# A change to a kernel

A Trainium2 kernel in Tile for eight cores. Each change is traced through the code before it is run; then its result is given, and at the end why.

## The inputs

From the reference program:

~~~python
kernel_name = 'mk_macaron_d1_jaxref_r8_ea3fe9'
_drawn_inputs = setup_float32
def setup_float32(seed: int=0):
    np.random.seed(seed)
    _w = jnp.asarray
    def _L0_attn_setup():
        import jax, jax.numpy as jnp
        import numpy as np
        import math
        WINDOW = 64
        N_HEAD = 16
        key = jax.random.key(0)
        ks = jax.random.split(key, 5)
        B, L, D = (2, 512, 128)
        s = 0.02
        return {'x': jax.random.normal(ks[0], (B, L, D), dtype=jnp.float32), 'Wq': jax.random.normal(ks[1], (D, D), dtype=jnp.float32) * s, 'bq': jnp.zeros((D,), jnp.float32), 'Wk': jax.random.normal(ks[2], (D, D), dtype=jnp.float32) * s, 'bk': jnp.zeros((D,), jnp.float32), 'Wv': jax.random.normal(ks[3], (D, D), dtype=jnp.float32) * s, 'bv': jnp.zeros((D,), jnp.float32), 'Wo': jax.random.normal(ks[4], (D, D), dtype=jnp.float32) * s, 'bo': jnp.zeros((D,), jnp.float32)}
    _L0_attn_in = _L0_attn_setup()
    def _L0_ffn_setup():
        import jax, jax.numpy as jnp
        import numpy as np
        B, L, D = (2, 128, 128)
        HID, E, K = (256, 8, 2)
        key = jax.random.key(0)
        ks = jax.random.split(key, 4)
        std = 0.02
        return {'x': jax.random.normal(ks[0], (B, L, D), dtype=jnp.float32), 'router_scale': jnp.ones((D,), dtype=jnp.float32), 'router_w': jax.random.normal(ks[1], (D, E), dtype=jnp.float32) * std, 'gating_w': jax.random.normal(ks[2], (E, 2, HID, D), dtype=jnp.float32) * std, 'linear_w': jax.random.normal(ks[3], (E, HID, D), dtype=jnp.float32) * std, 'per_expert_scale': jnp.ones((E,), dtype=jnp.float32)}
    _L0_ffn_in = _L0_ffn_setup()
    _d = {'L0_attn_x': _L0_attn_in['x'], 'L0_attn_Wq': _L0_attn_in['Wq'], 'L0_attn_bq': _L0_attn_in['bq'], 'L0_attn_Wk': _L0_attn_in['Wk'], 'L0_attn_bk': _L0_attn_in['bk'], 'L0_attn_Wv': _L0_attn_in['Wv'], 'L0_attn_bv': _L0_attn_in['bv'], 'L0_attn_Wo': _L0_attn_in['Wo'], 'L0_attn_bo': _L0_attn_in['bo'], 'L0_ffn_router_scale': _L0_ffn_in['router_scale'], 'L0_ffn_router_w': _L0_ffn_in['router_w'], 'L0_ffn_gating_w': _L0_ffn_in['gating_w'], 'L0_ffn_linear_w': _L0_ffn_in['linear_w'], 'L0_ffn_per_expert_scale': _L0_ffn_in['per_expert_scale']}
    _x0 = _d['L0_attn_x']
    _d['L0_attn_x'] = jax.random.normal(jax.random.fold_in(jax.random.key(0), 1), (16, 256, 128), dtype=_x0.dtype)
    del _x0
    return _d
def setup_float32(seed=0):
    import zlib
    import numpy as np
    out = dict(_drawn_inputs(seed))
    spreads = {'L0_attn_bq': (0.0, 0.8),
     'L0_attn_bk': (0.0, 0.8),
     'L0_attn_bv': (0.0, 0.381),
     'L0_attn_bo': (0.0, 0.1),
     'L0_ffn_router_scale': (1.0, 0.6),
     'L0_ffn_per_expert_scale': (1.0, 0.6)}
    factors = {'L0_attn_Wq': 8.0,
     'L0_attn_Wk': 8.0,
     'L0_attn_Wv': 8.0,
     'L0_ffn_router_w': 8.0,
     'L0_ffn_gating_w': 8.0,
     'L0_ffn_linear_w': 8.0}
    for name, (base, spread) in spreads.items():
        noise = np.random.default_rng([zlib.crc32(name.encode()), seed]).standard_normal(out[name].shape)
        drawn = base * np.exp(spread * noise) if base else spread * noise
        out[name] = jnp.asarray(drawn.astype(out[name].dtype))
    for name, factor in factors.items():
        out[name] = (out[name] * factor).astype(out[name].dtype)
    return out
def setup_inputs():
    return {k: jnp.asarray(v).astype(jnp.bfloat16) for k, v in setup_float32(0).items()}
~~~

## The kernel

This version passes the check below. Parts that the changes do not touch are left out, as marked.

~~~python
import math
import concourse.bass as bass
from concourse import mybir
from concourse.masks import make_identity
F32 = mybir.dt.float32
F32R = mybir.dt.float32r
F16 = mybir.dt.float16
BF16 = mybir.dt.bfloat16
ACT = mybir.ActivationFunctionType
OP = mybir.AluOpType
AX = mybir.AxisListType
NB = 2
TT = 2
D = 128
E = 8
H = 16
DH = 8
HID = 256
def input_shard_spec():
    return {"L0_attn_x": (("core_a", "core_b", "hbm"), None, None)}
def kernel(tc, ins, outs):
    nc = tc.nc
    with (
        tc.sbuf_pool(name="const", bufs=1) as cp,
        tc.sbuf_pool(name="work", bufs=2) as wp,
        tc.psum_pool(name="pg", bufs=2) as pg,
        tc.psum_pool(name="pm", bufs=2) as pm,
        tc.psum_pool(name="p1", bufs=1) as p1,
        tc.tile_pool(name="dram", bufs=1, space=bass.MemoryType.DRAM) as dp,
    ):
        Kernel(tc, nc, ins, outs, cp, wp, pg, pm, p1, dp).run()
ORDER = """
vo0 s32 mj mask one selm st23 ng0 st24 vo1 wr pw23 wt0 pw24 wa0 xn23 wd0 sh3 ~14 wt1 xn24 pes pt23 wd1 wa1
pt24 hi3 wt2 sh4 hi4 lo3 lo4 ~2 pl3 wa2 wd2 G0.2 lg3 mp3 pl4 ng2 ge0.2 H0.2 ng1 z3 lg4 th3 G0.0 mp4 z4
G0.4 c3 a10.2 th4 pc3 ge0.0 H0.0 c4 cT3 pc4 a10.0 G0.1 L2 ge0.4 W0 H0.4 cT4 L3 ge0.1 G0.3 L0 a10.4 D0.0
H0.1 A0 ge0.3 L1 H0.3 a10.1 G0.5 a10.3 wt3 ge0.5 A1 wd3 wa3 H0.5 D0.1 am0.1 am0.0 A2 G0.6 D0.2 am0.2 l0.0
ge0.6 am0.3 H0.6 a10.5 D0.3 l0.1 A3 W1 G0.7 am0.5 am0.4 l0.2 ge0.7 H0.7 a10.6 D1.0 l0.3 a10.7 G1.1 am0.6
l0.4 ge1.1 H1.1 am0.7 l0.5 a11.1 G1.2 l0.6 D1.1 ge1.2 H1.2 am1.1 D1.2 l0.7 a11.2 G1.4 yT0 D1.3 G1.7 am1.2
ge1.4 py0 ge1.7 H1.4 st10 x10 H1.7 a11.4 G1.6 pw10 G1.0 a11.7 ge1.6 am1.4 H1.6 xn10 ge1.0 H1.0 am1.7 pt10
a11.0 G1.3 xa0 A4 a11.6 am1.0 ge1.3 pq0 G1.5 q0 am1.6 H1.3 k0 A5 qe0 H1.5 ge1.5 kd0 A6 a11.3 l1.0 X0
S0.0.1 a11.5 l1.1 am1.3 pv0 mx0.0.2 l1.2 va0 S0.1.0 mx0.0.3 am1.5 ~4 l1.3 mx0.1.0 ~2 S0.1.1 l1.4 mx0.1.1
vd0 ~3 l1.5 mx0.1.3 S0.0.0 l1.6 mx0.1.2 ~3 l1.7 mx0.0.0 pm0.1 yT1 mT0.1 mx0.0.1 py1 P0.1.0 x11 st11 P0.1.1
ex0.1.1 pw11 pm0.0 ex0.1.0 xn11 mT0.0 ex0.1.3 ~13 pt11 P0.0.0 xa1 ex0.1.2 py2 pq1 ex0.0.1 st12 po0.1 q1 k1
P0.0.1 qe1 pw12 ex0.0.0 ro0.1 kd1 x12 ex0.0.2 xn12 ~7 S1.0.1 ex0.0.3 pt12 mx1.0.2 pot0.1 xa2 ~3 S1.0.0
oT0.1 mx1.0.3 pq2 pv2 q2 po0.0 mx1.0.0 va2 k2 qe2 ~6 pv1 ro0.0 S2.1.1 va1 mx1.0.1 ~2 pot0.0 vd1 oT0.0
mx2.1.2 ~8 pm1.0 S2.1.0 mT1.0 mx2.1.3 pwo0.0 ~3 pwo0.1 mx2.1.1 P1.0.0 mx2.1.0 ex1.0.0 x20 ~8 pm2.1 P1.0.1
st20 mT2.1 ex1.0.1 ex1.0.2 ~7 P2.1.0 pw20 ex1.0.3 ex2.1.1 sh0 xn20 ~6 po1.0 ex2.1.0 pt20 ro1.0 P2.1.1 xf0
pot1.0 hi0 ex2.1.2 ~7 J0.3 ex2.1.3 J0.1 pl0 oT1.0 Y0 ~1 po2.1 lg0 mp0 pwo1.0 z0 ro2.1 th0 x21 gl0.1 c0 ~17
pot2.1 st21 ~2 C0.0 oT2.1 gl0.3 ~1 pwo2.1 xs0.0 pw21 ~1 J0.0 x22 J0.7 sh1 xn21 gl0.0 C0.1 st22 K0.0 gl0.7
K0.1 a20.0 J0.4 cs0.1 J0.2 pw22 a20.1 pt21 gl0.4 n0.0 C0.3 sh2 gl0.2 xn22 J0.6 xs0.1 xf1 n0.1 gl0.6 xs0.3
pt22 K0.3 xf2 K0.2 hi1 kc0.3 J0.5 hi2 a20.2 pl2 C0.2 gl0.5 a20.3 K0.6 lg2 xs0.2 pl1 n0.2 kc0.6 K0.7 z2
J2.1 mp2 a20.6 a20.7 K0.4 th2 n0.3 gl2.1 c2 J2.0 a20.4 K0.5 gl2.0 C2.1 a20.5 J2.3 cs2.1 n0.4 lg1 J1.3
gl2.3 mp1 n0.5 xs2.1 C2.0 gl1.3 z1 n0.6 xs2.0 K2.3 th1 n0.7 kc2.3 c1 J2.2 F0 K2.0 gl2.2 C1.0 a22.3 a22.0
K2.2 J1.2 kc2.2 xs1.0 J1.0 K2.1 gl1.2 n2.0 a22.2 a22.1 C1.1 gl1.0 K1.0 J1.1 cs1.1 a21.0 n2.1 gl1.1 K1.1
xs1.1 n2.2 a21.1 ~3 n2.3 K1.2 F2 K1.3 a21.2 n1.0 a21.3 ~3 n1.1 ~3 n1.2 ~3 n1.3 F1
"""
OTHER = """
cT3 am0.0 am0.2 am0.5 am1.6 am1.7 xs0.1 a20.3 a20.6 xs1.1 xs2.1 a22.2 a22.3
""".split()
class Node:
    def __init__(self, name, eng, dur, reads, writes, fn, ready=0.0):
        self.name, self.eng, self.dur, self.fn, self.ready = name, eng, dur, fn, ready
        self.reads, self.writes = reads, writes
class Unit:
    def __init__(self, b, ts):
        self.b, self.ts, self.n = b, ts, len(ts)
        self.N = 128 * self.n
        self.base = 256 * b + 128 * ts[0]
        self.per = 2 // self.n
    def blocks(self, s):
        return [(e, k) for e in range(s * self.per, (s + 1) * self.per) for k in range(2)]
    @property
    def steps(self):
        return range(E // self.per)
class Kernel:
    def __init__(self, tc, nc, ins, outs, cp, wp, pg, pm, p1, dp=None):
        self.tc, self.nc, self.ins, self.outs = tc, nc, ins, outs
        self.cp, self.wp, self.pg, self.pm, self.p1, self.dp = cp, wp, pg, pm, p1, dp
        self.batches = [Unit(0, [0, 1]), Unit(1, [0, 1])]
        self.units = [Unit(0, [0, 1]), Unit(1, [0]), Unit(1, [1])]
        self.t = {}
        self.sum = None
    def misc(self, shape, dt=F32, name="misc"):
        return self.pm.tile(shape, dt, name=name, tag="misc")
    def loads(self):
        nc, cp, ins = self.nc, self.cp, self.ins
        x = ins["L0_attn_x"]
        self.xb = cp.tile([128, NB * TT, D], BF16, name="xb")
        nc.sync.dma_start(out=self.xb[:], in_=x[:, :, :].rearrange("b (t p) d -> p (b t) d", p=128))
        self.rwb = cp.tile([128, E], BF16, name="rwb")
        nc.scalar.dma_start(out=self.rwb[:], in_=ins["L0_ffn_router_w"][:, :])
        self.rsb = cp.tile([128, 1], BF16, name="rsb")
        nc.scalar.dma_start(out=self.rsb[:], in_=ins["L0_ffn_router_scale"].rearrange("(d o) -> d o", o=1))
        self.pesb = cp.tile([128, E], BF16, name="pesb")
        nc.scalar.dma_start(
            out=self.pesb[:],
            in_=ins["L0_ffn_per_expert_scale"].rearrange("(o e) -> o e", o=1).to_broadcast([128, E]),
        )
        self.gwn = cp.tile([128, 4 * E, D], BF16, name="gwn")
        gsrc = ins["L0_ffn_gating_w"].rearrange("e g (k p) d -> p (e g k) d", p=128)
        for i in range(4):
            nc.sync.dma_start(out=self.gwn[:, 8 * i:8 * i + 8, :], in_=gsrc[:, 8 * i:8 * i + 8, :])
        self.linb = cp.tile([128, 2 * E, D], BF16, name="linb")
        nc.sync.dma_start(out=self.linb[:], in_=ins["L0_ffn_linear_w"].rearrange("e (k p) d -> p (e k) d", p=128))
        self.wan = cp.tile([128, 4, D], BF16, name="wan")
        for i, n in enumerate(("Wq", "Wk", "Wv", "Wo")):
            nc.sync.dma_start(out=self.wan[:, i, :], in_=ins["L0_attn_" + n][:, :])
    def consts(self):
        nc, cp, ins = self.nc, self.cp, self.ins
        zero = self.zero = cp.tile([128, 512], BF16, name="zero")
        nc.vector.memset(zero[:], 0.0)
        warm = self.p1.tile([128, 512], F32, name="warm", tag="y")
        for i in range(9):
            nc.tensor.matmul(warm[:], zero[:, 0:128], zero[:])
        nc.scalar.preload_act_table(ACT.Gelu_apprx_tanh)
        self.idf = cp.tile([128, 128], F32, name="idf")
        make_identity(nc, self.idf[:])
        self.nhalf = cp.tile([128, NB * TT], F32, name="nhalf")
        nc.gpsimd.memset(self.nhalf[:], -0.5)
        self.idb = cp.tile([128, 128], BF16, name="idb")
        nc.vector.tensor_copy(self.idb[:], self.idf[:])
        self.idh = cp.tile([128, 128], F16, name="idh")
        nc.vector.tensor_copy(self.idh[:], self.idf[:])
    def bias_loads(self):
        nc, cp, ins = self.nc, self.cp, self.ins
        self.bcb = cp.tile([128, 3], BF16, name="bcb")
        for i, n in enumerate(("bq", "bk", "bv")):
            nc.sync.dma_start(out=self.bcb[:, i:i + 1], in_=ins["L0_attn_" + n].rearrange("(d o) -> d o", o=1))
        self.bo = cp.tile([1, D], BF16, name="bo")
        nc.sync.dma_start(out=self.bo[:], in_=ins["L0_attn_bo"].rearrange("(o d) -> o d", o=1))
    def const_nodes(self, node):
        nc, cp = self.nc, self.cp
        @node("wr", "DVE", .8, (), ["wr"], ready=12.0)
        def _():
            wr = self.wr = cp.tile([128, E], F32, name="wr")
            rs32 = cp.tile([128, 1], F32, name="rs32")
            nc.vector.tensor_copy(rs32[:], self.rsb[:])
            nc.vector.tensor_scalar(wr[:], self.rwb[:], rs32[:], 1.0 / math.sqrt(D), OP.mult, OP.mult)
            self.whl = cp.tile([128, 2, E], BF16, name="whl")
            nc.vector.tensor_copy(self.whl[:, 0, :], wr[:])
            nc.vector.tensor_sub(self.whl[:, 1, :], wr[:], self.whl[:, 0, :])
        @node("pes", "DVE", .08, (), ["pes"], ready=14.6)
        def _():
            self.pesq = cp.tile([128, E], F32, name="pesq")
            nc.vector.tensor_scalar(self.pesq[:], self.pesb[:], 0.25, None, OP.mult)
        @node("mj", "DVE", .2, (), ["mj"])
        def _():
            self.mj = cp.tile([128, 4], F32, name="mj")
            nc.vector.tensor_reduce(
                self.mj[:], self.idf[:].rearrange("p (g j r) -> p j g r", j=4, r=8), AX.XY, OP.add)
        @node("mask", "DVE", .2, ["mj"], ["mask"])
        def _():
            self.maskj = cp.tile([128, 4, 64], F16, name="maskj")
            nc.vector.tensor_copy(self.maskj[:], self.mj[:].unsqueeze(2).to_broadcast([128, 4, 64]))
        @node("s32", "DVE", .09, (), ["s32"])
        def _():
            self.s32 = cp.tile([128, 4], F32, name="s32")
            nc.vector.tensor_reduce(
                self.s32[:], self.idf[:].rearrange("p (g i) -> p i g", i=32)[:, 0:4, :], AX.X, OP.add)
        @node("selm", "Pool", .55, ["s32"], ["selm"])
        def _():
            self.selm = cp.tile([128, 4, 128], BF16, name="selm")
            nc.gpsimd.tensor_copy(self.selm[:], self.s32[:].unsqueeze(2).to_broadcast([128, 4, 128]))
        @node("one", "Pool", .22, (), ["one"])
        def _():
            self.bone = cp.tile([128, 64], F16, name="bone")
            nc.gpsimd.memset(self.bone[:], 1.0 / 32)
            self.one = cp.tile([1, 128], BF16, name="one")
            nc.gpsimd.memset(self.one[:], 1.0)
        for b in range(NB):
            @node(f"vo{b}", "Pool", .67, (), [f"vo{b}"])
            def _(b=b):
                v = self.vaug[b] = cp.tile([128, 4, H, 9], F16, name=f"vaug{b}")
                nc.gpsimd.memset(v[:], 1.0)
                nc.gpsimd.memset(v[64:128, 3, :, :], 0.0)
        for iu, u in enumerate(self.units):
            @node(f"ng{iu}", "Pool", .15 * u.n, (), [f"ng{iu}"])
            def _(u=u):
                u.negm = cp.tile([128, u.n, 4, 32], BF16, name=f"negm{u.base}")
                nc.gpsimd.memset(u.negm[:], 0.0)
    def attn_weights(self):
        nc, cp = self.nc, self.cp
        self.wop = cp.tile([128, 2, 2, 8, 8], BF16, name="wop")
# ... lines 184 to 195 left out
        self.wqkv = cp.tile([128, 3, 128], F32R, name="wqkv")
        nc.scalar.copy(self.wqkv[:], pt[:, 0:3, :])
        self.waT = cp.tile([128, 3, 128], F16, name="waT")
        nc.scalar.copy(self.waT[:], pt[:, 3:6, :])
        yield
        self.bcol = cp.tile([128, 3], F32, name="bcol")
        nc.vector.tensor_copy(self.bcol[:], self.bcb[:])
        self.bqs = cp.tile([128, 1], F32, name="bqs")
        nc.vector.tensor_scalar(self.bqs[:], self.bcol[:, 0:1], 1.0 / math.sqrt(DH), None, OP.mult)
        bvb = cp.tile([128, 128], F16, name="bvb")
        nc.vector.tensor_copy(bvb[:], self.bcol[:, 2:3].to_broadcast([128, 128]))
        yield
        pb = self.misc([128, 128], name="pb")
        nc.tensor.matmul(pb[:], bvb[:], self.waT[:, 2, :], start=True, stop=False)
        nc.tensor.matmul(pb[:], self.one[:], self.bo[:], start=False, stop=True)
        yield
        bias = cp.tile([128, 128], F32, name="bias")
        nc.scalar.copy(bias[:], pb[:])
        yield
        self.brow = cp.tile([128, 128], F16, name="brow")
        nc.gpsimd.tensor_copy(self.brow[:], bias[:])
        for r in (slice(32, 64), slice(96, 128)):
            nc.gpsimd.tensor_sub(self.brow[r], bias[r], self.brow[r])
        yield
    def gate_weights(self, node, i):
        nc, t = self.nc, self.t
        @node(f"wt{i}", "PE", .45, [], [f"g{i % 2}:ptg{i}"], ready=12.95 + 1.46 * i)
        def _():
            pt = t["ptg", i] = self.pg.tile([128, 8, 128], BF16, name="ptg", tag=f"g{i % 2}")
            for j in range(8):
                nc.tensor.transpose(pt[:, j, :], self.gwn[:, 8 * i + j, :], self.idb[:])
        @node(f"wa{i}", "ACT", .48, [f"g{i % 2}:ptg{i}"], [f"w{i}a"])
        def _():
            nc.scalar.copy(self.gwT[:, 8 * i:8 * i + 4, :], t["ptg", i][:, 0:4, :])
        act = f"wd{i}" in OTHER
        @node(f"wd{i}", "ACT" if act else "DVE", .48 if act else .33, [f"g{i % 2}:ptg{i}"], [f"w{i}b"])
        def _():
            (nc.scalar.copy if act else nc.vector.tensor_copy)(
                self.gwT[:, 8 * i + 4:8 * i + 8, :], t["ptg", i][:, 4:8, :])
    def keep_warm(self, n):
        if self.sum is None and "warm" not in self.t:
            self.t["warm"] = self.p1.tile([128, 512], F32, name="warm", tag="y")
        ap = self.t["warm"][:] if self.sum is None else self.sum
        while n:
            k = min(n, ap.shape[1] // 128)
            n -= k
            self.nc.tensor.matmul(ap[:, 0:128 * k], self.zero[:, 0:128], self.zero[:, 0:128 * k], start=self.sum is None,
                                  stop=self.sum is None, skip_group_check=True)
    def lin_weights(self, i):
        self.nc.gpsimd.tensor_copy(self.lin[:, 4 * i:4 * i + 4, :], self.linb[:, 4 * i:4 * i + 4, :])
    def transposed(self, xn, T):
        pt = self.misc([128, T * 128], name="pt")
        for t in range(T):
            self.nc.tensor.transpose(pt[:, 128 * t:128 * t + 128], xn[:, t, :], self.idf[:])
        return pt
    def nodes(self):
        nc, wp, pg, p1, t = self.nc, self.wp, self.pg, self.p1, self.t
        out = []
        def node(name, eng, dur, reads=(), writes=(), ready=0.0):
            def add(fn):
                out.append(Node(name, eng, dur, list(reads), list(writes), fn, ready))
                return fn
            return add
        U = self.units
        self.vaug = [None] * NB
        self.const_nodes(node)
        for i in range(4):
            self.gate_weights(node, i)
        for i in range(4):
            node(f"L{i}", "Pool", .55, [], [f"lin{i}"], ready=20.4)(lambda i=i: self.lin_weights(i))
        for i, (eng, dur, rd, wr) in enumerate((
                ("Pool", .46, [], ["wop"]), ("PE", .42, ["wop"], ["misc:ptw"]), ("ACT", .74, ["misc:ptw"], ["waT"]),
                ("DVE", .45, [], ["bcol"]), ("PE", .2, ["waT", "bcol", "one"], ["misc:pb"]),
                ("ACT", .16, ["misc:pb"], ["bias"]), ("Pool", 1.0, ["bias"], ["brow"]))):
            node(f"A{i}", eng, dur, rd, wr, ready=22.0 if i == 3 else 21.0)(lambda: next(self.A))
        for b, u in enumerate(self.batches):
            iu = 3 + b
            self.route_nodes(node, iu, u)
            @node(f"W{b}", "SP", 2.1, [f"cT{iu}"], [f"cd{b}"])
            def _(iu=iu):
                t["cd", iu] = self.dp.tile([E, 256], F32, name=f"cd{iu}")
                nc.sync.dma_start(out=t["cd", iu][:], in_=t["cT", iu][:])
            for p in range(E // 2):
                @node(f"D{b}.{p}", "SP", 1.3 if p else 3.5, [f"cbs{b}.{p - 1}" if p else f"cd{b}"], [f"cbs{b}.{p}"])
                def _(iu=iu, p=p):
                    c = t["cbs", iu, p] = wp.tile([128, 2, 256], F32, name=f"cbs{iu}{p}", bufs=1)
                    nc.sync.dma_start(out=c[:], in_=t["cd", iu][2 * p:2 * p + 2, :].rearrange(
                        "(o e) n -> o e n", o=1).to_broadcast([128, 2, 256]))
        for b, u in enumerate(self.batches):
            self.ffn1_nodes(node, b, u)
        for iu, u in enumerate(U):
# ... lines 287 to 293 left out
    def ffn1_nodes(self, node, iu, u):
        nc, wp, pg, p1, t = self.nc, self.wp, self.pg, self.p1, self.t
        shape = [128, 1, 2, u.N]
        for s in u.steps:
# ... lines 298 to 300 left out
            def gate(i, bl=bl, k=k):
                g = t[f"g{i}", k] = pg.tile([128, 2, u.N], F32, name=f"g{i}")
                for x, (e, kk) in enumerate(bl):
                    for n, h in enumerate((t["hi", 3 + iu], t["lo", 3 + iu])):
                        nc.tensor.matmul(g[:, x, :], self.gwT[:, 4 * e + 2 * i + kk, :], h[:],
                                         start=(n == 0), stop=(n == 1))
            node(f"G{k}", "PE", .53, ws + [f"hi{3 + iu}", f"lo{3 + iu}"], [f"g0:{k}"])(lambda gate=gate: gate(0))
            node(f"H{k}", "PE", .53, ws + [f"hi{3 + iu}", f"lo{3 + iu}"], [f"g1:{k}"])(lambda gate=gate: gate(1))
            @node(f"ge{k}", "ACT", .48, [f"g0:{k}"], [f"h:{k}"])
            def _(k=k):
                t["h", k] = wp.tile([128, 2, u.N], F32, name="h0", bufs=4)
                nc.scalar.activation(t["h", k][:], t["g0", k][:], ACT.Gelu_apprx_tanh)
            @node(f"a1{k}", "DVE", .6, [f"g1:{k}", f"h:{k}"], [f"a1:{k}"])
            def _(k=k):
                t["a1", k] = wp.tile([128, 2, u.N], F32, name="a1", bufs=8)
                nc.vector.tensor_tensor(t["a1", k][:], t["g1", k][:], t["h", k][:], OP.mult)
            dve = f"am{k}" in OTHER
            @node(f"am{k}", "DVE" if dve else "Pool", .6 if dve else 1.22,
                  [f"a1:{k}", f"cbs{iu}.{s // 2}"], [f"a:{k}"])
            def _(k=k, s=s, dve=dve):
                a = t["a", k] = wp.tile(shape, F32R, name="a", bufs=8)
                c = t["cbs", 3 + iu, s // 2][:, s % 2:s % 2 + 1, :]
                (nc.vector if dve else nc.gpsimd).tensor_tensor(
                    a[:], t["a1", k][:].rearrange("p (e k) n -> p e k n", k=2),
                    c.unsqueeze(2).to_broadcast(shape), OP.mult)
            @node(f"l{k}", "PE", .27,
                  [f"a:{k}"] + sorted({f"lin{e // 2}" for e, _ in bl}) + ([f"y:{iu}"] if s else []), [f"y:{iu}"])
            def _(k=k, s=s, bl=bl):
                if s == 0:
                    t["y", iu] = p1.tile([128, u.N], F32, name="y")
                    t.pop("warm", None)
                self.sum = t["y", iu][:] if s < E - 1 else None
                for x, (e, kk) in enumerate(bl):
                    w, a = self.lin[:, 2 * e + kk, :], t["a", k][:].rearrange("p e k n -> p (e k) n")[:, x, :]
                    nc.tensor.matmul(t["y", iu][:], w, a, start=(e == 0 and kk == 0), stop=False, skip_group_check=True)
                if s == E - 1:
                    for x in range(u.n):
                        nc.tensor.matmul(t["y", iu][:, 128 * x:128 * x + 128], self.xb[:, u.base // 128 + x, :], self.idb[:],
                                         start=False, stop=True, skip_group_check=True)
        @node(f"yT{iu}", "ACT", .26, [f"y:{iu}"], [f"yT{iu}"])
        def _():
            t["yT", iu] = wp.tile([128, u.N], F32, name=f"yT{iu}", bufs=1)
            nc.scalar.copy(t["yT", iu][:], t["y", iu][:])
        for i, v in enumerate(self.units):
            if v.b != u.b:
                continue
            @node(f"py{i}", "PE", .14 * v.n, [f"yT{iu}"], [f"misc:py{i}"])
            def _(i=i, v=v):
                t["py", i] = self.misc([128, v.n, D], name="py")
                for x in range(v.n):
                    c = 128 * (v.ts[0] + x)
                    nc.tensor.transpose(t["py", i][:, x, :], t["yT", iu][:, c:c + 128], self.idf[:])
            @node(f"x1{i}", "ACT", .26 if v.n == 2 else .16, [f"misc:py{i}", f"ve1{i}"], [f"x1{i}"])
            def _(i=i, v=v):
                t["x1", i] = wp.tile([128, v.n, D], F32, name=f"x1{i}", bufs=1)
                nc.scalar.copy(t["x1", i][:], t["py", i][:])
    def source(self, key, iu):
        return self.xb[:, 2 * iu - 6:2 * iu - 4, :] if iu > 2 else self.t["py" if key == "1" else "x2", iu]
    def norm_nodes(self, node, iu, u, key):
# ... lines 360 to 364 left out
        def _():
            x = self.source(key, iu)
            st = wp.tile([128, u.n, 6], F32, name="st" + k, bufs=1)
            mv = t["mv", k] = wp.tile([128, u.n, 2], F32, name="mv" + k, bufs=1)
            for i in range(u.n):
                nc.vector.bn_stats(st[:, i, :], x[:, i, :])
            for i in range(u.n):
                nc.vector.bn_aggr(mv[:, i, :], st[:, i, :])
            t["ve", k] = wp.tile([128, u.n], F32, name="ve" + k, bufs=1)
            nc.vector.tensor_scalar(t["ve", k][:], mv[:, :, 1], 1e-5, None, OP.add)
        @node(f"pw{k}", "Pool", .66 if two else .5, [f"ve{k}"], [f"rs{k}"])
        def _():
            t["rs", k] = wp.tile([128, u.n], F32, name="rs" + k, bufs=1)
            nc.gpsimd.tensor_tensor(t["rs", k][:], t["ve", k][:], self.nhalf[:, 0:u.n], OP.pow)
        @node(f"xn{k}", "DVE", .26 * u.n, [f"rs{k}"] + src + ([f"x1{iu}"] if key == "1" else []), [f"xn{k}"])
        def _():
            x, mv, rs = self.source(key, iu), t["mv", k], t["rs", k]
            xn = t["xn", k] = wp.tile([128, u.n, D], F32, name="xn" + k, bufs=1)
            for i in range(u.n):
                nc.vector.tensor_scalar(
                    xn[:, i, :], x[:, i, :], mv[:, i, 0:1], rs[:, i:i + 1], OP.subtract, OP.mult)
        @node(f"pt{k}", "PE", .22 * u.n, [f"xn{k}"], [f"misc:pt{k}"])
        def _():
            t["pt", k] = self.transposed(t["xn", k], u.n)
    def attn_nodes(self, node, iu, u):
        nc, wp, pg, p1, t = self.nc, self.wp, self.pg, self.p1, self.t
        self.norm_nodes(node, iu, u, "1")
        two, t0, b = u.n == 2, u.ts[0], u.b
        @node(f"xa{iu}", "ACT", .26 if two else .16, [f"misc:pt1{iu}"], [f"xa{iu}"])
        def _():
            if ("xaT", b) not in t:
                t["xaT", b] = wp.tile([128, TT * 128], F32R, name=f"xaT{b}", bufs=1)
                t["kT", b] = wp.tile([128, 64 + TT * 128], F16, name=f"kT{b}", bufs=1)
            nc.scalar.copy(t["xaT", b][:, 128 * t0:128 * t0 + u.N], t["pt", f"1{iu}"][:])
        xcols = slice(128 * t0, 128 * t0 + u.N)
        @node(f"pq{iu}", "PE", .4 if two else .3, [f"xa{iu}", "waT"], [f"misc:pq{iu}"])
        def _():
            t["pq", iu] = self.misc([128, 2, u.N], name="pq")
            for i in range(2):
                nc.tensor.matmul(t["pq", iu][:, i, :], self.wqkv[:, i, :], t["xaT", b][:, xcols])
        @node(f"q{iu}", "ACT", .36 if two else .25, [f"misc:pq{iu}", "bcol"], [f"q{iu}"])
        def _():
            t["q", iu] = wp.tile([128, u.N], F16, name=f"q{iu}", bufs=1)
            nc.scalar.activation(t["q", iu][:], t["pq", iu][:, 0, :], ACT.Identity, bias=self.bqs[:],
                                 scale=1.0 / math.sqrt(DH))
        @node(f"qe{iu}", "DVE", .6 if two else .33, [f"q{iu}", "mask"], [f"qe{iu}"])
        def _():
            qe = t["qe", iu] = wp.tile([128, 2 * u.n, 4, 64], F16, name=f"qe{iu}", bufs=1)
            shape = [128, 2 * u.n, 4, 64]
            nc.vector.tensor_tensor(
                qe[:], t["q", iu][:].rearrange("p (c n) -> p c n", n=64).unsqueeze(2).to_broadcast(shape),
                self.maskj[:].unsqueeze(1).to_broadcast(shape), OP.mult)
        @node(f"k{iu}", "ACT", .36 if two else .25, [f"misc:pq{iu}", "bcol"], [f"k{iu}"])
        def _():
            nc.scalar.activation(t["kT", b][:, 64 + 128 * t0:64 + 128 * t0 + u.N], t["pq", iu][:, 1, :],
                                 ACT.Identity, bias=self.bcol[:, 1:2])
# ... lines 421 to 429 left out
        def _():
            pv = t["pv", iu] = self.misc([128, w1 - w0, 128], name="pv")
            for w in range(w0, w1):
                nc.tensor.matmul(pv[:, w - w0, :], t["xaT", b][:, 64 * w:64 * w + 128], self.wqkv[:, 2, :])
        @node(f"va{iu}", "ACT", .16 + .1 * (w1 - w0 - 1), [f"misc:pv{iu}", f"vo{b}"], [f"va{iu}"])
        def _():
            nc.scalar.copy(va()[:, w0:w1, :, 0:8], t["pv", iu][:].rearrange("p w (h r) -> p w h r", r=8))
# ... lines 437 to 443 left out
        def keys(c, g):
            return t["kT", b][32 * g:32 * g + 32, 64 * c:64 * c + 128]
        def queries(c, g, j, n):
            return t["qe", iu][32 * g:32 * g + 32, c - 2 * t0, j:j + n, :].rearrange("p j q -> p (j q)")
        for tt in u.ts:
            for h in range(2):
                ks = [f"{iu}.{tt}.{g}" for g in (2 * h, 2 * h + 1)]
                @node(f"S{iu}.{tt}.{h}", "PE", .36, [f"qe{iu}"] + t[f"kdeps{iu}"], [f"g{1 - h}:S{k}" for k in ks])
                def _(tt=tt, h=h, ks=ks):
                    for k in ks:
                        t["S", k] = pg.tile([128, 2, 2, 128], F32, name="s", tag=f"g{1 - h}")
                    for c2 in range(2):
                        for jj in range(2):
                            for i, k in enumerate(ks):
                                g, c = 2 * h + i, 2 * tt + c2
                                nc.tensor.matmul(t["S", k][:, c2, jj, :], queries(c, g, 2 * jj, 2), keys(c, g))
                for i, k in enumerate(ks):
                    @node(f"mx{k}", "DVE", .6, [f"g{1 - h}:S{k}", f"ng{iu}"], [f"mx{k}"])
                    def _(tt=tt, g=2 * h + i, k=k):
                        nc.vector.tensor_reduce(
                            u.negm[:, tt - t0, g, 0:4], t["S", k][:].rearrange("p a b k -> p (a b) k"),
                            AX.X, OP.max, negate=True)
        for tt in u.ts:
            k = f"{iu}.{tt}"
            @node(f"pm{k}", "PE", .1, [f"mx{k}.{g}" for g in range(4)], [f"misc:pm{k}"])
            def _(tt=tt, k=k):
                t["pm", k] = self.misc([128, 128], BF16, name="pmx")
                nc.tensor.transpose(t["pm", k][:], u.negm[:, tt - t0, :, :].rearrange("p g i -> p (g i)"), self.idb[:])
            @node(f"mT{k}", "ACT", .16, [f"misc:pm{k}"], [f"mT{k}"])
            def _(k=k):
                t["mT", k] = wp.tile([128, 128], BF16, name=f"mT{k}", bufs=1)
                nc.scalar.copy(t["mT", k][:], t["pm", k][:])
        for tt in u.ts:
            i = tt - t0
            for h in range(2):
                ks = [f"{iu}.{tt}.{g}" for g in (2 * h, 2 * h + 1)]
                @node(f"P{iu}.{tt}.{h}", "PE", .65, [f"mT{iu}.{tt}", "selm", f"qe{iu}"] + t[f"kdeps{iu}"],
                      [f"g{h}:P{k}" for k in ks])
                def _(tt=tt, h=h, ks=ks):
                    for k in ks:
                        t["sT", k] = pg.tile([128, 2, 256], F32, name="sT", tag=f"g{h}")
                    for c2 in range(2):
                        c = 2 * tt + c2
                        for i, k in enumerate(ks):
                            g = 2 * h + i
                            nc.tensor.matmul(t["sT", k][:, c2, :], keys(c, g), queries(c, g, 0, 4),
                                             start=True, stop=False, skip_group_check=True)
                        for jj in range(2):
                            for i, k in enumerate(ks):
                                g = 2 * h + i
                                nc.tensor.matmul(
                                    t["sT", k][:, c2, 128 * jj:128 * jj + 128],
                                    self.selm[32 * g:32 * g + 32, 2 * c2 + jj, :],
                                    t["mT", f"{iu}.{tt}"][32 * g:32 * g + 32, :],
                                    start=False, stop=(jj == 1), skip_group_check=True)
                for i, k in enumerate(ks):
                    @node(f"ex{k}", "ACT", .48, [f"g{h}:P{k}"], [f"p{k}"])
                    def _(tt=tt, g=2 * h + i, k=k):
                        if ("p", iu, tt) not in t:
                            t["p", iu, tt] = wp.tile([128, 4, 512], F16, name=f"p{iu}{tt}", bufs=1)
                        nc.scalar.activation(
                            t["p", iu, tt][:, g, :], t["sT", k][:].rearrange("p a n -> p (a n)"), ACT.Exp)
            @node(f"po{iu}.{tt}", "PE", .45, vdep + [f"p{iu}.{tt}.{g}" for g in range(4)], [f"cb:po{iu}.{tt}"])
            def _(tt=tt):
                po = t["po", iu, tt] = p1.tile([128, 2, 8, 9], F32, name="po", tag="cb")
                p = t["p", iu, tt]
                for c2 in range(2):
                    c = 2 * tt + c2
                    var = 3 if c == 0 else c - 1
                    for gp in range(8):
                        g, jj = gp // 2, gp % 2
                        for j in range(2):
                            i = 256 * c2 + 128 * jj + 64 * j
                            nc.tensor.matmul(
                                po[64 * j:64 * j + 64, c2, gp, :], p[:, g, i:i + 64], va()[:, var, 2 * gp + j, :])
            @node(f"ro{iu}.{tt}", "DVE", .9, [f"cb:po{iu}.{tt}"], [f"o{iu}.{tt}"])
            def _(tt=tt):
                po = t["po", iu, tt]
                rec = wp.tile([128, 2, 8], F32, name="rec")
                o = t["o", iu, tt] = wp.tile([128, 2, 8, 8], F16, name=f"o{iu}{tt}", bufs=1)
                nc.vector.reciprocal(rec[:], po[:, :, :, 8])
                nc.vector.tensor_tensor(
                    o[:], po[:, :, :, 0:8], rec[:].unsqueeze(3).to_broadcast([128, 2, 8, 8]), OP.mult)
            @node(f"pot{iu}.{tt}", "PE", .1, [f"o{iu}.{tt}"], [f"misc:pot{iu}.{tt}"])
            def _(tt=tt):
                t["pot", iu, tt] = self.misc([128, 128], F16, name="pot")
                nc.tensor.transpose(
                    t["pot", iu, tt][:], t["o", iu, tt][:].rearrange("p a g r -> p (a g r)"), self.idh[:])
            @node(f"oT{iu}.{tt}", "ACT", .16, [f"misc:pot{iu}.{tt}"], [f"oT{iu}.{tt}"])
            def _(tt=tt):
                t["oT", iu, tt] = wp.tile([128, 128], F16, name=f"oT{iu}{tt}", bufs=1)
                nc.scalar.copy(t["oT", iu, tt][:], t["pot", iu, tt][:])
            @node(f"pwo{iu}.{tt}", "PE", .35, [f"oT{iu}.{tt}", "brow", "one"] + ([f"misc:pwo{iu}"] if tt > t0 else []),
                  [f"misc:pwo{iu}"])
            def _(tt=tt, i=tt - t0):
                if i == 0:
                    t["pwo", iu] = self.misc([128, u.n, D], name="pwo")
                pw, oT = t["pwo", iu], t["oT", iu, tt]
                for c2 in range(2):
                    r = slice(64 * c2, 64 * c2 + 64)
                    for j in range(2):
                        nc.tensor.matmul(pw[r, i, :], oT[r, 64 * j:64 * j + 64], self.waT[r, j, :],
                                         start=(j == 0), stop=False)
                    nc.tensor.matmul(pw[r, i, :], self.bone[r, :], self.brow[r, :], start=False, stop=True)
        @node(f"x2{iu}", "DVE", .33 if two else .2, [f"misc:pwo{iu}", f"x1{iu}"], [f"x2{iu}"])
        def _():
            t["x2", iu] = wp.tile([128, u.n, D], F32, name=f"x2{iu}", bufs=1)
            nc.vector.tensor_add(t["x2", iu][:], t["pwo", iu][:], t["x1", iu][:])
    def route_nodes(self, node, iu, u):
# ... lines 553 to 556 left out
        if iu > 2:
            @node(f"hi{iu}", "ACT", .26, [f"misc:pt{k}"], [f"hi{iu}"])
            def _():
                t["hi", iu] = wp.tile([128, u.N], BF16, name=f"hi2{iu}", bufs=1)
                nc.scalar.copy(t["hi", iu][:], t["pt", k][:])
            @node(f"lo{iu}", "DVE", .33, [f"misc:pt{k}", f"hi{iu}"], [f"lo{iu}"])
            def _():
                t["lo", iu] = wp.tile([128, u.N], BF16, name=f"lo2{iu}", bufs=1)
                nc.vector.tensor_sub(t["lo", iu][:], t["pt", k][:], t["hi", iu][:])
        else:
            @node(f"xf{iu}", "ACT", .26 if two else .16, [f"misc:pt{k}"], [f"xf{iu}"])
            def _():
                t["xf", iu] = wp.tile([128, u.N], F32, name=f"xf{iu}", bufs=1)
                nc.scalar.copy(t["xf", iu][:], t["pt", k][:])
            @node(f"hi{iu}", "DVE", .33 if two else .2, [f"misc:pt{k}", f"xf{iu}"], [f"hi{iu}"])
            def _():
                t["hi", iu] = wp.tile([128, u.N], BF16, name=f"hi2{iu}", bufs=1)
                nc.vector.tensor_copy(t["hi", iu][:], t["pt", k][:])
        @node(f"sh{iu}", "Pool", 1.6 if two else 1.4, [f"rs{k}"], [f"sh{iu}"])
        def _():
            rs, mv = t["rs", k], t["mv", k]
            v2 = wp.tile([128, T], F32, name="v2" + k, bufs=1)
            nc.gpsimd.tensor_tensor(v2[:], rs[:], rs[:], OP.mult)
            nc.gpsimd.tensor_tensor(v2[:], v2[:], mv[:, :, 1], OP.mult)
            nc.gpsimd.tensor_scalar(v2[:], v2[:], 1e-6, None, OP.add)
            sh = t["sh", iu] = wp.tile([128, T], F32, name="sh" + k, bufs=1)
            nc.gpsimd.tensor_tensor(sh[:], v2[:], self.nhalf[:, 0:T], OP.pow)
            ns = t["ns", iu] = wp.tile([128, T], F32, name="ns" + k, bufs=1)
            nc.gpsimd.tensor_tensor(ns[:], sh[:], self.nhalf[:, 0:T], OP.mult)
        @node(f"pl{iu}", "PE", .12, ([f"hi{iu}", f"lo{iu}"] if iu > 2 else [f"xf{iu}"]) + ["wr"], [f"misc:pl{iu}"])
        def _():
            pl = t["pl", iu] = self.misc([128, T, E], name="pl")
            for x in range(T):
                if iu < 3:
                    nc.tensor.matmul(pl[:, x, :], t["xf", iu][:, 128 * x:128 * x + 128], self.wr[:])
                    continue
                for i, h in enumerate((t["hi", iu], t["lo", iu])):
                    for j in range(2):
                        nc.tensor.matmul(pl[:, x, :], h[:, 128 * x:128 * x + 128], self.whl[:, j, :],
                                         start=(i == 0 and j == 0), stop=(i == 1 and j == 1))
        @node(f"lg{iu}", "DVE", .08 * T, [f"misc:pl{iu}"], [f"lg{iu}"])
        def _():
            m8 = t["m8", iu] = wp.tile([128, T, 8], F32, name="m8" + k, bufs=1)
            for x in range(T):
                nc.vector.max(m8[:, x, :], t["pl", iu][:, x, :])
        @node(f"z{iu}", "DVE", .07 * T, [f"lg{iu}", f"sh{iu}"], [f"z{iu}"])
        def _():
            z = t["z", iu] = wp.tile([128, T], F32, name="z" + k, bufs=1)
            m8 = t["m8", iu]
            for x in range(T):
                nc.vector.scalar_tensor_tensor(
                    z[:, x:x + 1], m8[:, x, 0:1], m8[:, x, 1:2], t["ns", iu][:, x:x + 1], OP.add, OP.mult)
        @node(f"mp{iu}", "DVE", .08 * T, [f"misc:pl{iu}", f"lg{iu}", "pes"], [f"mp{iu}"])
        def _():
            mp = t["mp", iu] = wp.tile([128, T, E], F32, name="mp" + k, bufs=1)
            for x in range(T):
                nc.vector.scalar_tensor_tensor(
                    mp[:, x, :], t["pl", iu][:, x, :], t["m8", iu][:, x, 1:2], self.pesq[:], OP.is_ge, OP.mult)
        @node(f"th{iu}", "ACT", .12 * T, [f"misc:pl{iu}", f"z{iu}", f"mp{iu}"], [f"th{iu}"])
        def _():
            th = t["th", iu] = wp.tile([128, T, E], F32, name="th" + k, bufs=1)
            for x in range(T):
                nc.scalar.activation(th[:, x, :], t["pl", iu][:, x, :], ACT.Tanh,
                                     bias=t["z", iu][:, x:x + 1], scale=t["sh", iu][:, x:x + 1])
        @node(f"c{iu}", "DVE", .1, [f"th{iu}", f"mp{iu}"], [f"c{iu}"])
        def _():
            c = t["c", iu] = wp.tile([128, T, E], F32 if iu > 2 else F16, name="c" + k, bufs=1)
            nc.vector.scalar_tensor_tensor(c[:], t["th", iu][:], 1.0, t["mp", iu][:], OP.add, OP.mult)
# ... lines 625 to 627 left out
        def _():
            t["pc", iu] = self.misc([E, T, 128], name="pc")
            for x in range(T):
                nc.tensor.transpose(t["pc", iu][:, x, :], t["c", iu][:, x, :], self.idf[:])
# ... lines 632 to 634 left out
        def _():
            t["cT", iu] = wp.tile([E, u.N], F32, name=f"cT2{iu}", bufs=1)
            (nc.scalar.copy if act else nc.vector.tensor_copy)(
                t["cT", iu][:], t["pc", iu][:].rearrange("p t k -> p (t k)"))
    def ffn2_nodes(self, node, iu, u):
        nc, wp, pg, p1, t = self.nc, self.wp, self.pg, self.p1, self.t
        ne = 2 * u.per
        for p in range(E // ne):
            @node(f"C{iu}.{p}", "PE", .27, [f"c{iu}"], [f"cb:C{iu}.{p}"])
            def _(p=p):
                cb = t["cb2", iu, p] = p1.tile([128, ne, u.N], F32, name="cb2", tag="cb")
                for i in range(ne):
                    e = ne * p + i
                    for x in range(u.n):
                        nc.tensor.matmul(cb[:, i, 128 * x:128 * x + 128],
                                         t["c", iu][:, x, e:e + 1].to_broadcast([128, 128]), self.idh[:])
            copied = f"xs{iu}.{p}" in OTHER
            if copied:
                @node(f"cs{iu}.{p}", "ACT", .48, [f"cb:C{iu}.{p}"], [f"cs:{iu}.{p}"])
                def _(p=p):
                    t["cs", iu, p] = wp.tile([128, ne, u.N], BF16, name="cs", bufs=3)
                    nc.scalar.copy(t["cs", iu, p][:], t["cb2", iu, p][:])
            @node(f"xs{iu}.{p}", "DVE", .33 if copied else .6,
                  [f"cs:{iu}.{p}" if copied else f"cb:C{iu}.{p}", f"hi{iu}"], [f"xs:{iu}.{p}"])
            def _(p=p, copied=copied):
                xs = t["xs", iu, p] = wp.tile([128, ne, u.N], BF16, name="xs", bufs=6)
                nc.vector.tensor_tensor(xs[:], t["cs" if copied else "cb2", iu, p][:],
                                        t["hi", iu][:].unsqueeze(1).to_broadcast([128, ne, u.N]), OP.mult)
        for s in u.steps:
            k, bl = f"{iu}.{s}", u.blocks(s)
            @node(f"J{k}", "PE", .27, [f"hi{iu}"], [f"g0:J{k}"])
            def _(k=k, bl=bl):
                g = t["J", k] = pg.tile([128, len(bl), u.N], F32, name="g0")
                for x, (e, kk) in enumerate(bl):
                    nc.tensor.matmul(g[:, x, :], self.gwT[:, 4 * e + kk, :], t["hi", iu][:])
            @node(f"gl{k}", "ACT", .48, [f"g0:J{k}"], [f"h2:{k}"])
            def _(k=k, bl=bl):
                t["h2", k] = wp.tile([128, len(bl), u.N], BF16, name="h2", bufs=10)
                nc.scalar.activation(t["h2", k][:], t["J", k][:], ACT.Gelu_apprx_tanh)
            @node(f"K{k}", "PE", .27, sorted({f"xs:{iu}.{e // ne}" for e, _ in bl}), [f"g1:K{k}"])
            def _(k=k, bl=bl):
                g = t["K", k] = pg.tile([128, len(bl), u.N], F32, name="g1")
                for x, (e, kk) in enumerate(bl):
                    nc.tensor.matmul(g[:, x, :], self.gwT[:, 4 * e + 2 + kk, :], t["xs", iu, e // ne][:, e % ne, :])
            if f"a2{k}" in OTHER:
                @node(f"kc{k}", "ACT", .48, [f"g1:K{k}"], [f"kc:{k}"])
                def _(k=k, bl=bl):
                    t["kc", k] = wp.tile([128, len(bl), u.N], BF16, name="kc", bufs=4)
                    nc.scalar.copy(t["kc", k][:], t["K", k][:])
                @node(f"a2{k}", "Pool", 1.22, [f"kc:{k}", f"h2:{k}"], [f"a2:{k}"])
                def _(k=k, bl=bl):
                    t["a2", k] = wp.tile([128, len(bl), u.N], BF16, name="a2", bufs=6)
                    nc.gpsimd.tensor_tensor(t["a2", k][:], t["kc", k][:], t["h2", k][:], OP.mult)
            else:
                @node(f"a2{k}", "DVE", .6, [f"g1:K{k}", f"h2:{k}"], [f"a2:{k}"])
                def _(k=k, bl=bl):
                    t["a2", k] = wp.tile([128, len(bl), u.N], BF16, name="a2", bufs=6)
                    nc.vector.tensor_tensor(t["a2", k][:], t["K", k][:], t["h2", k][:], OP.mult)
            @node(f"n{k}", "PE", .27, [f"a2:{k}"] + ([f"y:f{iu}"] if s else []), [f"y:f{iu}"])
            def _(k=k, s=s, bl=bl):
                if s == 0:
                    t["y2", iu] = p1.tile([128, u.n, D], F32, name="y2", tag="y")
                    t.pop("warm", None)
                self.sum = t["y2", iu][:].rearrange("p i d -> p (i d)") if s < u.steps[-1] else None
                for x, (e, kk) in enumerate(bl):
                    for i in range(u.n):
                        nc.tensor.matmul(
                            t["y2", iu][:, i, :], t["a2", k][:, x, 128 * i:128 * i + 128], self.linb[:, 2 * e + kk, :],
                            start=(e == 0 and kk == 0 and i == 0), stop=(e == E - 1 and kk == 1), skip_group_check=True)
        node(f"F{iu}", "DVE", .33 if u.n == 2 else .2, [f"y:f{iu}"], [f"out{iu}"])(lambda: self.finish(iu))
    def run(self):
        nc, tc, cp, wp = self.nc, self.tc, self.cp, self.wp
        E_ = mybir.EngineType
        U = self.units
        every = [cp.tile([128, 8, u.n, D], BF16, name=f"every{u.base}") for u in U]
        mine = [cp.tile([128, u.n, D], BF16, name=f"mine{u.base}") for u in U]
        out = self.outs[0].rearrange("(r b) (t p) d -> b t p r d", b=NB, p=128)
        with tc.collective(replica_groups=[list(range(8))], shared_outs=[e[:] for e in every], sems=len(U)) as cc:
            def finish(i):
                u = U[i]
                nc.vector.tensor_add(mine[i][:], self.t["y2", i][:], self.t["x2", i][:])
                inc = cc.remote_dma_broadcast_einops(
                    every[i][:].rearrange("p r t d -> p r (t d)"), mine[i][:].rearrange("p t d -> p (t d)"),
                    remote_sem=cc.sems[i], repeat="R p f -> S p R f")
                cc.wait_inc(cc.sems[i], inc, acquire=[every[i][:]])
                for j, t in enumerate(u.ts):
                    nc.sync.dma_start(out=out[u.b, t], in_=every[i][:, :, j, :])
            self.finish = finish
            with tc.manual_schedule(engines={E_.PE, E_.DVE, E_.Pool, E_.Activation}):
                self.loads()
                self.bias_loads()
                self.consts()
                self.A = self.attn_weights()
                self.gwT = cp.tile([128, 4 * E, D], BF16, name="gwT")
                self.lin = cp.tile([128, 2 * E, D], F32R, name="lin")
                nodes = {n.name: n for n in self.nodes()}
                order = ORDER.split()
                for name in order:
                    if name[0] == "~":
                        self.keep_warm(int(name[1:]))
                    else:
                        nodes[name].fn()
~~~

## The check

Each version is built for the chip and then run in the instruction-level simulator with its race detector on. The run must end, and the outputs must be finite and agree with the reference within bounds. A version can fail by a data race, a semaphore race, a deadlock, NaN or inf, wrong values, a read of memory that it has not written, or a refusal by the build. The simulator fills memory that was never written with NaN and refuses most reads of bytes that still belong to an earlier tile. Tile gives a tile its slot at its first write; tiles of one tag take their slots in the order in which the code first writes them, while other ready work may be reordered; a deadlock over slots is found when the kernel is built.

## Change 1, to the kernel above

~~~diff
--- before.py
+++ after.py
@@ -30,8 +30,8 @@
     ):
         Kernel(tc, nc, ins, outs, cp, wp, pg, pm, p1, dp).run()
 ORDER = """
-vo0 s32 mj mask one selm st23 ng0 st24 vo1 wr pw23 wt0 pw24 wa0 xn23 wd0 sh3 ~14 wt1 xn24 pes pt23 wd1 wa1
-pt24 hi3 wt2 sh4 hi4 lo3 lo4 ~2 pl3 wa2 wd2 G0.2 lg3 mp3 pl4 ng2 ge0.2 H0.2 ng1 z3 lg4 th3 G0.0 mp4 z4
+vo0 s32 mj mask one selm st23 ng0 st24 vo1 wr pw23 wt0 pw24 wa0 xn23 wd0 sh3 ~16 wt1 xn24 pes pt23 wd1 wa1
+pt24 hi3 ~1 wt2 sh4 hi4 lo3 lo4 ~2 pl3 wa2 wd2 G0.2 lg3 mp3 pl4 ng2 ge0.2 H0.2 ng1 z3 lg4 th3 G0.0 mp4 z4
 G0.4 c3 a10.2 th4 pc3 ge0.0 H0.0 c4 cT3 pc4 a10.0 G0.1 L2 ge0.4 W0 H0.4 cT4 L3 ge0.1 G0.3 L0 a10.4 D0.0
 H0.1 A0 ge0.3 L1 H0.3 a10.1 G0.5 a10.3 wt3 ge0.5 A1 wd3 wa3 H0.5 D0.1 am0.1 am0.0 A2 G0.6 D0.2 am0.2 l0.0
 ge0.6 am0.3 H0.6 a10.5 D0.3 l0.1 A3 W1 G0.7 am0.5 am0.4 l0.2 ge0.7 H0.7 a10.6 D1.0 l0.3 a10.7 G1.1 am0.6
@@ -39,20 +39,21 @@
 ge1.4 py0 ge1.7 H1.4 st10 x10 H1.7 a11.4 G1.6 pw10 G1.0 a11.7 ge1.6 am1.4 H1.6 xn10 ge1.0 H1.0 am1.7 pt10
 a11.0 G1.3 xa0 A4 a11.6 am1.0 ge1.3 pq0 G1.5 q0 am1.6 H1.3 k0 A5 qe0 H1.5 ge1.5 kd0 A6 a11.3 l1.0 X0
 S0.0.1 a11.5 l1.1 am1.3 pv0 mx0.0.2 l1.2 va0 S0.1.0 mx0.0.3 am1.5 ~4 l1.3 mx0.1.0 ~2 S0.1.1 l1.4 mx0.1.1
-vd0 ~3 l1.5 mx0.1.3 S0.0.0 l1.6 mx0.1.2 ~3 l1.7 mx0.0.0 pm0.1 yT1 mT0.1 mx0.0.1 py1 P0.1.0 x11 st11 P0.1.1
-ex0.1.1 pw11 pm0.0 ex0.1.0 xn11 mT0.0 ex0.1.3 ~13 pt11 P0.0.0 xa1 ex0.1.2 py2 pq1 ex0.0.1 st12 po0.1 q1 k1
-P0.0.1 qe1 pw12 ex0.0.0 ro0.1 kd1 x12 ex0.0.2 xn12 ~7 S1.0.1 ex0.0.3 pt12 mx1.0.2 pot0.1 xa2 ~3 S1.0.0
-oT0.1 mx1.0.3 pq2 pv2 q2 po0.0 mx1.0.0 va2 k2 qe2 ~6 pv1 ro0.0 S2.1.1 va1 mx1.0.1 ~2 pot0.0 vd1 oT0.0
-mx2.1.2 ~8 pm1.0 S2.1.0 mT1.0 mx2.1.3 pwo0.0 ~3 pwo0.1 mx2.1.1 P1.0.0 mx2.1.0 ex1.0.0 x20 ~8 pm2.1 P1.0.1
-st20 mT2.1 ex1.0.1 ex1.0.2 ~7 P2.1.0 pw20 ex1.0.3 ex2.1.1 sh0 xn20 ~6 po1.0 ex2.1.0 pt20 ro1.0 P2.1.1 xf0
-pot1.0 hi0 ex2.1.2 ~7 J0.3 ex2.1.3 J0.1 pl0 oT1.0 Y0 ~1 po2.1 lg0 mp0 pwo1.0 z0 ro2.1 th0 x21 gl0.1 c0 ~17
-pot2.1 st21 ~2 C0.0 oT2.1 gl0.3 ~1 pwo2.1 xs0.0 pw21 ~1 J0.0 x22 J0.7 sh1 xn21 gl0.0 C0.1 st22 K0.0 gl0.7
-K0.1 a20.0 J0.4 cs0.1 J0.2 pw22 a20.1 pt21 gl0.4 n0.0 C0.3 sh2 gl0.2 xn22 J0.6 xs0.1 xf1 n0.1 gl0.6 xs0.3
-pt22 K0.3 xf2 K0.2 hi1 kc0.3 J0.5 hi2 a20.2 pl2 C0.2 gl0.5 a20.3 K0.6 lg2 xs0.2 pl1 n0.2 kc0.6 K0.7 z2
-J2.1 mp2 a20.6 a20.7 K0.4 th2 n0.3 gl2.1 c2 J2.0 a20.4 K0.5 gl2.0 C2.1 a20.5 J2.3 cs2.1 n0.4 lg1 J1.3
-gl2.3 mp1 n0.5 xs2.1 C2.0 gl1.3 z1 n0.6 xs2.0 K2.3 th1 n0.7 kc2.3 c1 J2.2 F0 K2.0 gl2.2 C1.0 a22.3 a22.0
-K2.2 J1.2 kc2.2 xs1.0 J1.0 K2.1 gl1.2 n2.0 a22.2 a22.1 C1.1 gl1.0 K1.0 J1.1 cs1.1 a21.0 n2.1 gl1.1 K1.1
-xs1.1 n2.2 a21.1 ~3 n2.3 K1.2 F2 K1.3 a21.2 n1.0 a21.3 ~3 n1.1 ~3 n1.2 ~3 n1.3 F1
+vd0 ~3 l1.5 mx0.1.3 ~1 S0.0.0 l1.6 mx0.1.2 ~4 l1.7 mx0.0.0 ~2 pm0.1 yT1 mT0.1 mx0.0.1 ~8 py1 ~1 P0.1.0 x11
+st11 ~1 P0.1.1 ex0.1.1 pw11 ~1 pm0.0 ex0.1.0 xn11 mT0.0 ex0.1.3 ~14 pt11 ~1 P0.0.0 xa1 ex0.1.2 ~1 py2 ~1
+pq1 ex0.0.1 st12 po0.1 q1 k1 P0.0.1 qe1 pw12 ex0.0.0 ro0.1 kd1 x12 ex0.0.2 xn12 ~7 S1.0.1 ex0.0.3 pt12
+mx1.0.2 pot0.1 xa2 ~4 S1.0.0 oT0.1 mx1.0.3 pq2 pv2 q2 po0.0 mx1.0.0 va2 k2 qe2 ~6 pv1 ro0.0 S2.1.1 va1
+mx1.0.1 ~2 pot0.0 vd1 oT0.0 mx2.1.2 ~8 pm1.0 S2.1.0 mT1.0 mx2.1.3 pwo0.0 ~3 pwo0.1 mx2.1.1 ~1 P1.0.0
+mx2.1.0 ex1.0.0 x20 ~10 pm2.1 ~1 P1.0.1 st20 mT2.1 ex1.0.1 ex1.0.2 ~8 P2.1.0 pw20 ex1.0.3 ex2.1.1 sh0 xn20
+~7 po1.0 ex2.1.0 ~1 pt20 ro1.0 P2.1.1 xf0 pot1.0 hi0 ex2.1.2 ~7 J0.3 ex2.1.3 J0.1 pl0 oT1.0 Y0 ~1 po2.1
+lg0 mp0 pwo1.0 z0 ro2.1 th0 x21 gl0.1 c0 ~17 pot2.1 st21 ~2 C0.0 oT2.1 gl0.3 ~1 pwo2.1 xs0.0 pw21 ~1 J0.0
+x22 J0.7 sh1 xn21 gl0.0 C0.1 st22 K0.0 gl0.7 K0.1 a20.0 J0.4 cs0.1 J0.2 pw22 a20.1 pt21 gl0.4 n0.0 C0.3
+sh2 gl0.2 xn22 J0.6 xs0.1 xf1 n0.1 gl0.6 xs0.3 pt22 K0.3 xf2 K0.2 hi1 kc0.3 J0.5 hi2 a20.2 pl2 C0.2 gl0.5
+a20.3 K0.6 lg2 xs0.2 pl1 n0.2 kc0.6 K0.7 z2 J2.1 mp2 a20.6 a20.7 K0.4 th2 n0.3 gl2.1 c2 J2.0 a20.4 K0.5
+gl2.0 C2.1 a20.5 J2.3 cs2.1 n0.4 lg1 J1.3 gl2.3 mp1 n0.5 xs2.1 C2.0 gl1.3 z1 n0.6 xs2.0 K2.3 th1 n0.7
+kc2.3 c1 J2.2 F0 K2.0 gl2.2 C1.0 a22.3 a22.0 K2.2 J1.2 kc2.2 xs1.0 J1.0 K2.1 gl1.2 n2.0 a22.2 a22.1 C1.1
+gl1.0 K1.0 J1.1 cs1.1 a21.0 n2.1 gl1.1 K1.1 xs1.1 n2.2 a21.1 ~3 n2.3 K1.2 F2 K1.3 a21.2 n1.0 a21.3 ~3 n1.1
+~3 n1.2 ~3 n1.3 F1
 """
 OTHER = """
 cT3 am0.0 am0.2 am0.5 am1.6 am1.7 xs0.1 a20.3 a20.6 xs1.1 xs2.1 a22.2 a22.3
@@ -80,6 +81,7 @@
         self.units = [Unit(0, [0, 1]), Unit(1, [0]), Unit(1, [1])]
         self.t = {}
         self.sum = None
+        self.idle = "cb"
     def misc(self, shape, dt=F32, name="misc"):
         return self.pm.tile(shape, dt, name=name, tag="misc")
     def loads(self):
@@ -234,7 +236,7 @@
                 self.gwT[:, 8 * i + 4:8 * i + 8, :], t["ptg", i][:, 4:8, :])
     def keep_warm(self, n):
         if self.sum is None and "warm" not in self.t:
-            self.t["warm"] = self.p1.tile([128, 512], F32, name="warm", tag="y")
+            self.t["warm"] = self.p1.tile([128, 512], F32, name="warm", tag=self.idle)
         ap = self.t["warm"][:] if self.sum is None else self.sum
         while n:
             k = min(n, ap.shape[1] // 128)
@@ -328,8 +330,6 @@
             def _(k=k, s=s, bl=bl):
                 if s == 0:
                     t["y", iu] = p1.tile([128, u.N], F32, name="y")
-                    t.pop("warm", None)
-                self.sum = t["y", iu][:] if s < E - 1 else None
                 for x, (e, kk) in enumerate(bl):
                     w, a = self.lin[:, 2 * e + kk, :], t["a", k][:].rearrange("p e k n -> p (e k) n")[:, x, :]
                     nc.tensor.matmul(t["y", iu][:], w, a, start=(e == 0 and kk == 0), stop=False, skip_group_check=True)
@@ -505,6 +505,8 @@
                             t["p", iu, tt][:, g, :], t["sT", k][:].rearrange("p a n -> p (a n)"), ACT.Exp)
             @node(f"po{iu}.{tt}", "PE", .45, vdep + [f"p{iu}.{tt}.{g}" for g in range(4)], [f"cb:po{iu}.{tt}"])
             def _(tt=tt):
+                self.idle = "y"
+                t.pop("warm", None)
                 po = t["po", iu, tt] = p1.tile([128, 2, 8, 9], F32, name="po", tag="cb")
                 p = t["p", iu, tt]
                 for c2 in range(2):
~~~

### Trace

1. The diff, in its order.
- ORDER rows 1 and 2: `~14` becomes `~16`, and a `~1` is added after `hi3`.
- The later ORDER rows are rewrapped. Warm counts grow (`~3`→`~4`, `~13`→`~14`, `~8`→`~10`, `~7`→`~8`, `~6`→`~7`), and new `~1`, `~2`, `~8` tokens appear.
- `__init__` gains `self.idle = "cb"`.
- `keep_warm` takes its tile with `tag=self.idle` instead of `tag="y"`; the pool is `p1`, bufs=1.
- Node `l` loses `t.pop("warm", None)` and the assignment to `self.sum`.
- Node `po` gains `self.idle = "y"` and `t.pop("warm", None)` ahead of its `cb` tile.

2. Do real nodes change order under the rewrap? Old: `vd0 ~3 l1.5 mx0.1.3 S0.0.0 l1.6 mx0.1.2 ~3 l1.7 mx0.0.0 pm0.1 yT1 mT0.1 mx0.0.1 py1 P0.1.0 x11 st11 P0.1.1`. Without its `~` tokens the new text gives the same sequence. The same holds through `ex0.1.2 py2 pq1 ex0.0.1 st12 po0.1`, through `x20 pm2.1 P1.0.1 st20`, through `po1.0 ex2.1.0 pt20 ro1.0`, and to the final `n1.3 F1`. No node is lost, doubled or moved; only warm matmuls are added on PE.

3. PSUM space. `pg` has tags `g0` and `g1` at bufs=2, which is 4 banks. `misc` at bufs=2 takes 2. `p1` has `y` and `cb`, 2 more, so 8 of 8. The warm tile is [128,512] F32, 2048 bytes per partition, one bank. The `cb` tag already holds `cb2`, for unit 0 `[128, 2, 256]` F32, also 2048 bytes. The tag needs no larger slot and no new tag is introduced.

4. The `cb` tag, first trip. At `~16`, `self.sum` is None and "warm" is absent from `t`, so a tile is made under `cb` and first written by `matmul(ap[:, 0:512], ...)`; 16 is four matmuls of 512 columns. The operands are `self.zero[:, 0:128]` and `self.zero[:, 0:512]`, filled by the DVE memset in `consts`. Every call until the first `po` finds this same tile, since `self.sum` now stays None throughout ffn1.

5. The handover in `cb`. The first `po` in ORDER is `po0.1`. It pops "warm", then writes `po` under `cb`. The last use of the warm tile is the `~1` just before `pq1`, earlier on PE. The slot therefore frees on PE's own earlier work, and nothing reads warm. The Trainium skill's TensorE page states that matmuls start and complete in program order, so the po writes follow the warm writes. Could a later call still touch the old tile? The pop removes the only name, and `idle` is now "y" for the rest of the build. No warm tile enters `cb` again, and the following `po` and `cb2` tiles succeed each other as before.

6. Do po's values depend on what warm left? Each po matmul uses the default flags, as a complete group, over `po[64 * j:64 * j + 64, c2, gp, :]`. Together c2 (2), gp (8) and j (2) cover all 128 partitions and 144 columns. Each element is overwritten, none accumulated, so the zeros and set bits left by warm reach nothing.

7. The `y` tag up to ffn1's end. `consts` writes its own `warm` under `y` with nine matmuls. Next in that tag comes `t["y", 0]` at `l0.0`, on the same engine. `y` of batch 1 is first written at `l1.0`; its predecessor is read by `yT0`, which ORDER places well before `l1.0`. ACT's `yT0` waits only for the `l0.*` matmuls on PE, so no cycle forms.

8. Does removing `self.sum` from `l` harm the accumulation? Formerly a call between `l1.2` and `l1.3` added zero products into `y` with `start=False`. Now it writes warm in `cb` with `start=True`. The skill's PSUM page says such a flag clears bits over the 2 KiB bank that holds the output, and only that bank; `y` lies in another bank, and two live tiles never share one. The `y` group keeps start at `e == 0 and kk == 0`, adds steps 0 to 7, and then the `xb` residual with stop at `s == E - 1`. The removed terms were exact zeros, so the sum is unchanged.

9. Is the removed `t.pop` in `l` needed? It existed because warm sat in the slot that `y` takes. During ffn1 warm is in `cb`, so keeping it alive beside `y` blocks nothing. For batch 1, `l1.0` also precedes `po0.1`, so no `y`-tagged warm exists from `keep_warm` at that time.

10. Warm under `y`, first trip. After `po0.1` the next token is `~7`, after `xn12`. It makes a new tile in `y`, whose previous owner `t["y", 1]` is last read by `yT1`. That ACT node stands far earlier, and PE has already consumed its result in `py1` and `py2`, so the wait is met.

11. Middle trips. `po0.0` pops that warm, and the following `~6` makes another `y` tile. Its predecessor's last access is the `~4` before `S1.0.0`, on PE. `po1.0` pops again and the new `~1` before `pt20` makes a third; `po2.1` pops and `~17` makes a fourth. Each is write after write on one in-order engine with no reader, so neither a foreign wait nor stale data comes in.

12. Last trips. `n0.0` makes `y2` under `y` and pops warm, whose last use is the `~1` before `J0.0`. `self.sum` is then the `y2` view until step 7. `F0` reads `y2` before `n2.0` takes the slot, and `F2` stands before `n1.0`. No `~` token lies between `n0.7` and `n2.0`, nor between `n2.3` and `n1.0`. The `~3` tokens after `n2.2`, `n1.0`, `n1.1` and `n1.2` find a live sum and add zeros with `start=False`, as in the diff's context.

13. Bank conflicts with other engines. While warm holds `cb`, no DVE or ACT instruction has a tile in it; in that tag `ro`, `cs` and `xs` read only `po` and `cb2`, whose slots begin after warm. While warm holds `y`, `yT1` is done and `F0` has not begun. The left-out parts include pieces of `nodes` and `attn_weights`, whose own printed nodes name only `misc` among the PSUM tags.

14. Forecast: it should pass. The riskiest new access is the warm tile in `cb` kept alive through ffn1 ahead of `po0.1`; `t.pop("warm", None)` with `self.idle = "y"` at the head of `po` closes it, since no warm write to `cb` follows. No fault was found to rank.

Verdict before the run: it passes the check (chance of passing: 96 in 100).

### Result

The version passed the check.

## Why change 1 passed

A near version deadlocked:

~~~text
concourse.bass_interp.DeadlockException: Deadlock detected!
Tile po_914 (needed by I-915, InstMatmult from kernel.py::516) is waiting for a slot of tag 'cb' of pool 'p1' (bufs=1); all of that tag's slots are held by warm_243.
If the tiles on a line above must be live at the same time, raise bufs= for their tag or give some of them another tag.
Core 0, ins I-916, InstMatmult from kernel.py::516 deadlocked waiting for instruction I-915, InstMatmult from kernel.py::516 to start in instruction I-916
Core 0, ins I-917, InstMatmult from kernel.py::516 deadlocked waiting for instruction I-915, InstMatmult from kernel.py::516 to start in instruction I-917
[cut]
~~~

From that version to this one (the hunks that bear on the fault; 2 others are left out):

~~~diff
--- before.py
+++ after.py
@@ -82,4 +82,5 @@
         self.t = {}
         self.sum = None
+        self.idle = "cb"
     def misc(self, shape, dt=F32, name="misc"):
         return self.pm.tile(shape, dt, name=name, tag="misc")
@@ -236,5 +237,5 @@
     def keep_warm(self, n):
         if self.sum is None and "warm" not in self.t:
-            self.t["warm"] = self.p1.tile([128, 512], F32, name="warm", tag="cb")
+            self.t["warm"] = self.p1.tile([128, 512], F32, name="warm", tag=self.idle)
         ap = self.t["warm"][:] if self.sum is None else self.sum
         while n:
@@ -505,4 +506,6 @@
             @node(f"po{iu}.{tt}", "PE", .45, vdep + [f"p{iu}.{tt}.{g}" for g in range(4)], [f"cb:po{iu}.{tt}"])
             def _(tt=tt):
+                self.idle = "y"
+                t.pop("warm", None)
                 po = t["po", iu, tt] = p1.tile([128, 2, 8, 9], F32, name="po", tag="cb")
                 p = t["p", iu, tt]
~~~

The likeliest break was the move of the long-lived warm tile into `cb`, the bufs=1 tag that `po` also uses. `keep_warm` now writes it there from `~16`, through ffn1, to the `~1` before `pq1`. The next claimant is `po0.1`. At its head `t.pop("warm", None)` drops the name and `self.idle = "y"` sends the next warm tile elsewhere. So `~7` after `xn12` opens a tile in `y`, whose owner `yT1` has already read. Warm's last access in `cb` thus precedes po's first write on PE.

The near version had `tag="cb"` and no pop in `po`. Its message says `po_914` waits for tag `cb`, "all of that tag's slots are held by warm_243". The likely pair is `po0.1` and the `~7` after it: warm stays in `t`, so that later PE matmul still writes it, cannot run before po, and po cannot get its slot. The rule, with which the message agrees, is that a slot stays held until its tile's last access. Of the differing lines, `self.idle` and the two lines in `po` remove that. The pop in `n`, which the printed kernel already has, is not needed for this ORDER: no `~` falls where `self.sum` is None after `n0.0` (not run alone).

The trace in hindsight. Step 5 decided it, with steps 10 and 11 for the move to `y`. Recounted: four `po` nodes, four tiles that `keep_warm` makes in `y` (`~7`, `~6`, `~1` before `pt20`, `~17`), 8 of 8 banks, 144 columns in `po`. Step 13 admits left-out parts of `nodes` and `attn_weights`; the verdict did not rest on them. The pass settles the doubts about slots, at the build, and about values, in the simulator; it settles nothing about a chip. The trace could have said what happens without the pop: the `~7` after `po0.1` would still write the old tile.

To carry over. When a cached scratch tile is moved to another bufs=1 tag, list every later claimant of that tag in issue order and check that the cached handle is dropped before each one, so that no later write of the old tile follows the claimant on the same engine.
